# A change to a kernel

A Trainium2 kernel in Tile. Each change is traced through the code before it is run; then its result is given, and at the end why.

## The inputs

The reference program's inputs, by name, type and shape:

~~~text
x: float32 [4, 512, 512]
ctx_1024: float32 [4, 512, 256]
mask_BxS2_bf1: bool [4, 512]
L0_attn_Wq_w: float32 [512, 512]
L0_attn_Wq_b: float32 [512]
L0_attn_Wk_w: float32 [32, 512]
L0_attn_Wk_b: float32 [32]
L0_attn_Wv_w: float32 [32, 512]
L0_attn_Wv_b: float32 [32]
L0_xattn_Wq: float32 [128, 256]
L0_xattn_bq: float32 [128]
L0_xattn_Wk: float32 [128, 256]
L0_xattn_bk: float32 [128]
L0_ffn_gate_up_packed: int32 [2816, 64]
L0_ffn_gate_up_scales: float16 [4, 2816]
L0_ffn_down_packed: int32 [512, 176]
L0_ffn_down_scales: float16 [11, 512]
L1_attn_Wqkv_w: float32 [1536, 512]
L1_attn_Wqkv_b: float32 [1536]
L1_attn_out_w: float32 [512, 512]
L1_attn_out_b: float32 [512]
L1_xattn_Wq: float32 [512, 2048]
L1_xattn_Wk: float32 [256, 1024]
L1_xattn_Wv: float32 [256, 1024]
L1_xattn_Wo: float32 [2048, 512]
L1_ffn_Wr: float32 [32, 512]
L1_ffn_U: float32 [32, 512, 16]
L1_ffn_V: float32 [32, 16, 512]
L1_ffn_attr: float32 [32, 32]
L1_ffn_Wa: float32 [1, 32]
~~~

## The kernel

This version passes the check below. Parts that the changes do not touch are left out, as marked.

~~~python
import heapq
import math
from contextlib import ExitStack, nullcontext
import concourse.bass as bass
import concourse.tile as tile
from concourse import mybir
from concourse.masks import make_identity
from concourse._compat import with_exitstack
F32 = mybir.dt.float32
F32R = mybir.dt.float32r
F16 = mybir.dt.float16
BF16 = mybir.dt.bfloat16
U16 = mybir.dt.uint16
# ... lines 14 to 17 left out
AX = mybir.AxisListType
P = 128
NB = 4
S = 512
D = 512
QT = S // P
KC = D // P
NH = 16
HD = 32
HG = P // HD
CD = 256
CC = CD // P
FI = 1408
NI = FI // P
XH = 128
NS = 32
R = 16
LN_EPS = 1e-5
RMS_EPS = 1e-6
BIG = 1e30
# ... lines 38 to 44 stand in the diff
ADD0, ADD1 = 1, 0
BANKS = {"mm": 5, "sc": 2, "acc": 1}
Y = "acc", "mm", "mm", "mm"
TAGS = {"pj": "mm", "st": "mm"}
LN0, LN1 = 1.5, 1.5
SUMS = 6.5
# ... lines 51 to 62 stand in the diff
        self.tile, self.ops = tile, ops
    def _op(name):
        return lambda self, *a, **k: View(self.tile, self.ops + ((name, a, k),))
    __getitem__, rearrange, bitcast = _op("__getitem__"), _op("rearrange"), _op("bitcast")
    unsqueeze, to_broadcast = _op("unsqueeze"), _op("to_broadcast")
    def real(self):
        got = self.tile.real()
        for name, a, k in self.ops:
            got = getattr(got, name)(*a, **k)
        return got
    def dtype(self):
        got = self.tile.dtype
        for name, a, _ in self.ops:
            got = a[0] if name == "bitcast" else got
        return got
    def box(self):
        got = [(0, n) for n in self.tile.shape]
        for name, a, _ in self.ops:
            if name == "bitcast":
                continue
            if name == "__getitem__":
                for d, i in enumerate(a[0] if isinstance(a[0], tuple) else a):
                    if isinstance(i, slice):
                        lo, hi, _ = i.indices(self.tile.shape[d])
                    else:
                        lo, hi = i, i + 1
                    got[d] = lo, hi
            break
        return tuple(got)
class Tile_:
    def __init__(self, shape, dtype, make, key, cap):
        self.shape, self.dtype, self.make, self.key, self.cap = shape, dtype, make, key, cap
        self.got, self.seen, self.slot = None, [], None
    def real(self):
        if self.got is None:
            self.got = self.make(self.slot)
        return self.got
class Pool_:
    def __init__(self, pool, bufs, n):
        self.pool, self.bufs, self.n = pool, bufs, n
    def tile(self, shape, dtype, **k):
        tag = k.get("tag") or k["name"]
        def make(slot):
            where = {} if slot is None else {"tag": f"{tag}.{slot}", "bufs": 1}
            return self.pool.tile(list(shape), dtype, name=k["name"], **where)
# ... lines 108 to 114 stand in the diff
        self.tasks = []
        for e in ("tensor", "vector", "scalar", "gpsimd", "sync"):
            setattr(self, e, RecordedEngine(self, e))
    def add(self, engine, name, a, k):
        outs = [v for v in (a[0], k.get("accum_out")) if isinstance(v, View)]
        if name == "tensor_tensor_reduce":
# ... lines 121 to 129 stand in the diff
            self.tasks.append(t)
        t.calls.append((name, a, k))
# ... lines 132 to 143 stand in the diff
                keep.append((box, t, w))
                v.tile.seen = keep
class RecordedEngine:
    def __init__(self, rec, engine):
        self.rec, self.engine = rec, engine
    def __getattr__(self, name):
        return lambda *a, **k: self.rec.add(self.engine, name, a, k)
def width(v):
    n = 1
    for lo, hi in v.box()[1:]:
        n *= hi - lo
    return n
def cost(engine, name, outs, ins, k, nth):
    n = width((outs or ins)[0])
    narrow = any(v.dtype() in (U8, U16, F16, BF16) for v in (outs or ins)[:1])
    if engine == "sync" or name == "dma_start":
        lo, hi = (outs or ins)[0].box()[0]
        return 0.65, n * (hi - lo) * (2 if narrow else 4) / 360e3
    if engine == "tensor":
        f = ins[-1].dtype() == F32
# ... lines 164 to 174 stand in the diff
            return 0.04 + n * 0.00083, 0
        return 0.95 if n < 64 else 0.17 + n * 0.00206, 0
    if engine == "scalar":
        accum = k.get("accum_out") is not None
        return 0.05 + n * 0.00083 + 0.093 * max(extra, accum) + 0.135 * accum, 0
    if name == "reciprocal":
# ... lines 181 to 185 left out
    sb = all(v.tile.key[0] != "ps" for v in ins)
# ... lines 187 to 198 left out
def arrange(tasks):
    for t in tasks:
        t.left, t.next, t.start = len(t.preds), [], None
    for t in tasks:
        for p in t.preds:
# ... lines 204 to 210 stand in the diff
                    tile.key, {"n": 0, "lo": 0, "got": set(), "free": [(0.0, i) for i in range(tile.cap)], "wait": []}
                )
                tile.at, tile.tag, tile.live = tag["n"], tag, False
# ... lines 214 to 220 left out
    events, due = [], set()
    def wake(t, e):
        ev = max(t, free[e]), e
        if ev not in due:
            due.add(ev)
            heapq.heappush(events, ev)
    def arm(t):
        est = 0.0
        for p in t.preds:
            est = max(est, p.end + LATENCY[p.engine].get(t.engine, 0.0))
        heapq.heappush(future[t.engine], (est, t.n, t))
        wake(est, t.engine)
    def room(t, now):
        for tile in t.tiles:
            if tile.cap and not tile.live:
                tag = tile.tag
                n = tile.at - tag["lo"] - sum(1 for g in tag["got"] if g < tile.at)
                if len(tag["free"]) <= n:
                    tag["wait"].append(t.engine)
                    return None
                at = sorted(tag["free"])[n if STRICT else 0][0]
# ... lines 242 to 245 left out
    def take(t, now):
# ... lines 247 to 251 left out
                tag["got"].add(tile.at)
# ... lines 253 to 261 left out
        if t.engine == "sync":
            dma["free"] = max(dma["free"], t.end + 0.65) + t.delay
            t.end = dma["free"] + 0.9
            dma["ends"].append(t.end)
            if len(dma["ends"]) >= 8:
                free["sync"] = max(free["sync"], dma["ends"][-8])
        for tile in t.tiles:
            if tile.cap:
                tile.users -= 1
                tile.end = max(tile.end, t.end)
                if not tile.users:
                    heapq.heappush(tile.tag["free"], (tile.end + SLOT, tile.slot))
                    for e in tile.tag["wait"]:
                        wake(tile.end + SLOT, e)
# ... lines 276 to 278 left out
            if not u.left:
                arm(u)
        wake(free[t.engine], t.engine)
# ... lines 282 to 288 stand in the diff
        if now < free[e]:
            continue
        while future[e] and future[e][0][0] <= now:
# ... lines 292 to 299 stand in the diff
            back.append((n, t))
        for b in back:
            heapq.heappush(ready[e], b)
        if got:
            take(got, now)
            done.append(got)
        elif future[e]:
            wake(future[e][0][0], e)
    assert len(done) == len(tasks), (len(done), len(tasks))
    return done
@with_exitstack
def decoder_kernel(ctx: ExitStack, tc: tile.TileContext, a: dict, out: bass.AP):
# ... lines 312 to 314 left out
    def pool(name, bufs, n=None, **k):
        return Pool_(ctx.enter_context(tc.tile_pool(name=name, bufs=bufs or 1, **k)), bufs, n or name)
    base = pool("base", None)
    small = pool("small", 4)
    wp = pool("weights", WBUFS)
    tp_ = pool("tiles", TBUFS)
# ... lines 321 to 329 stand in the diff
    nc.scalar.dma_start(mask8, a["mask_col"])
    scales16 = base.tile([P, 2 * NI * KC], F16, name="scales16")
    nc.scalar.dma_start(scales16, a["gu_cols"])
    scales = base.tile([P, 2 * NI * KC], F32, name="scales")
    ident = base.tile([P, P], F32, name="ident")
    make_identity(real, ident.real())
    identr = base.tile([P, P], F32R, name="identr")
    nc.vector.tensor_copy(identr, ident)
    ones = base.tile([P, HD], F32, name="ones")
# ... lines 339 to 346 left out
    nc.gpsimd.iota(desc_i, pattern=[[-1, NS]], base=NS, channel_multiplier=0)
    desc = base.tile([P, NS], F32, name="desc")
    nc.vector.tensor_copy(desc, desc_i)
# ... lines 350 to 355 stand in the diff
        for j, fn in enumerate(fns):
            clock["n"] += 1
            heapq.heappush(plan, (t0 + (t1 - t0) * (j + 0.5) / len(fns), clock["n"], fn))
    def after(dt, fn):
        put(clock["now"] + dt, clock["now"] + dt, [fn])
    def urgent(n):
        return tc.high_priority(n) if n else nullcontext()
    def f32(t):
        return t.bitcast(F32)
    def T(dt=F32, shape=(P, S), name="t"):
        return tp_.tile(list(shape), dt, tag="t", name=name)
    def pair(shape=(P, S), name="p"):
        return T(F32R, shape, name + "h"), T(F32R, shape, name + "l")
    def psum(tag):
        tag = TAGS.get(tag, tag)
        return ps.tile([P, S], F32, tag=tag, name=tag, bufs=BANKS[tag])
    def mm(dst, pairs, start=True, stop=True):
        for i, (l, r) in enumerate(pairs):
            nc.tensor.matmul(
                dst, lhsT=l, rhs=r, start=start and i == 0, stop=stop and i == len(pairs) - 1
            )
    def three(dst, pairs, start=True, stop=True):
        got = []
        for (lh, ll), (rh, rl) in pairs:
            got += [(lh, rh), (lh, rl), (ll, rh)]
        mm(dst, got, start, stop)
    def at(pr, *ix):
        return pr[0][ix], pr[1][ix]
    def split(pr, src, bias=None, dt=0.3):
        hi, lo = pr
        def high():
          with urgent(UH):
            if bias is None:
                nc.scalar.copy(hi, src)
            else:
                nc.scalar.activation(hi, src, AF.Identity, bias=bias)
        def low():
          with urgent(UL):
            if bias is None:
                nc.vector.tensor_tensor(lo, src, f32(hi), ALU.subtract)
            else:
                nc.vector.scalar_tensor_tensor(lo, src, bias, f32(hi), ALU.add, ALU.subtract)
        after(dt, high)
        after(dt + 0.7, low)
    def split_sbuf(pr, src, dt, act=False):
        hi, lo = pr
        after(dt, lambda: nc.scalar.copy(hi, src) if act else nc.vector.tensor_copy(hi, src))
        after(dt + 0.8, lambda: nc.gpsimd.tensor_tensor(lo, src, f32(hi), ALU.subtract))
    def inv_sqrt(dst, src):
        nc.gpsimd.tensor_tensor(dst, src, mhalf, ALU.pow)
    def add_to_x(t, src):
        nc.vector.tensor_tensor(x[:, t, :], x[:, t, :], src, ALU.add)
    tok = lambda t: slice(t * P, (t + 1) * P)
    ALL = slice(None)
    stored, early = {}, []
    def split_weight(key, src, cols, keep=True, act=False):
        w = wp.tile([P, 2, S], F32R, tag="w", name="w")
        st = T(name="ws")
        nc.sync.dma_start(st if cols is None else st.rearrange("p (c o) -> p c o", c=cols), src)
        split_sbuf((w[:, 0, :], w[:, 1, :]), st, 3.5, act)
        if keep:
            stored[key] = dram.tile([P, 2, S], F32R, name=f"scr_{len(stored)}")
            after(8, lambda: nc.sync.dma_start(f32(stored[key]), f32(w)))
        return w
    def weight(t, key, src, cols=None, keep=False):
        got = {}
        def load():
# ... lines 423 to 435 stand in the diff
        return parts
    def chunks(w):
        return w.rearrange("(c p) o -> p c o", p=P)
    def layernorm_T(t0, t1, b, before=None):
        st = {"hT": [None] * KC, "h": [None] * QT}
        def stats(t):
            if t == 0:
                st["mv"] = small.tile([P, QT, 2], F32, name="mv")
            s6 = small.tile([P, 6], F32, name="s6")
            nc.vector.bn_stats(s6, x[:, b * QT + t, :])
            nc.vector.bn_aggr(st["mv"][:, t, :], s6)
        def rstd():
            var = small.tile([P, QT], F32, name="var")
            nc.vector.tensor_scalar(var, st["mv"][:, :, 1], LN_EPS, None, ALU.add)
            st["rstd"] = small.tile([P, QT], F32, name="rstd")
            inv_sqrt(st["rstd"], var)
        def norm(t):
            h = st["h"][t] = T(name="h")
            nc.vector.tensor_scalar(
                h,
                x[:, b * QT + t, :],
                st["mv"][:, t, 0:1],
                st["rstd"][:, t : t + 1],
                ALU.subtract,
                ALU.mult,
            )
        def turn(c):
            tp = psum("pj")
            for t in range(QT):
                nc.tensor.transpose(tp[:, tok(t)], st["h"][t][:, c * P : (c + 1) * P], ident)
            st["hT"][c] = pair(name="hT")
            split(st["hT"][c], tp)
        m, n = t0 + (t1 - t0) * 0.45, t0 + (t1 - t0) * 0.7
        put(t0, m, [lambda t=t: stats(t) for t in range(QT)])
        put(m, m, [rstd])
        put(m + 0.1, n, [lambda t=t: norm(t) for t in range(QT)])
        put(n, t1, [lambda c=c: turn(c) for c in range(KC)])
        return st["hT"]
    def context(t, b):
        cT = []
        def load(c):
            st = T(name="cst")
            nc.sync.dma_start(st, a["ctxT"][c * P : (c + 1) * P, b * S : (b + 1) * S])
            pr = pair(name="cT")
            split_sbuf(pr, st, 3.5)
            cT.append(pr)
        put(t, t + 1, [lambda c=c: load(c) for c in range(CC)])
        return cT
    def project(t0, t1, w, hT, n, done, tag="pj"):
        pieces(t0, t1, n, lambda k: (w(k), at(hT[k])), done, tag)
    def pieces(t0, t1, n, operands, done, tag="pj", wide=False):
        got = {}
# ... lines 488 to 498 left out
        got = [T(F32R, name="stack") for _ in range(HG)]
# ... lines 500 to 504 left out
        for part in range(2):
# ... lines 506 to 511 left out
    def group(t0, per, u, keys, values, done, on_dve, lead):
        def score(h, t):
            if h == 0 and t == 0:
                u["nm"] = small.tile([P, QT, HG], F32, name="nm")
            sc = psum("sc")
            nc.tensor.matmul(
                sc, lhsT=u["qs"][h][0:M0, tok(t)], rhs=keys(h)[0:M0, :], start=True, stop=True
# ... lines 519 to 521 left out
                    nc.vector.tensor_reduce(u["nm"][:, t, h : h + 1], sc, AX.X, ALU.max, negate=True)
            after(0.3, most)
        def maxima():
            nm = u["nm"]
# ... lines 526 to 528 left out
            def turn():
                tag = TAGS.get("pj", "pj")
                tp = ps.tile([P, S], F32R, tag=tag, name="pjm", bufs=BANKS[tag])
                for t in range(QT):
                    nc.tensor.transpose(
                        tp[0 : 2 * HG, tok(t)],
                        nms[:, t, :, :].rearrange("p h j -> p (h j)"),
                        identr,
                    )
                mT = T(F32R, name="mT")
                after(0.3, lambda: nc.scalar.copy(mT[0 : 2 * HG, :], f32(tp)[0 : 2 * HG, :]))
                for h in range(HG):
                    after(
                        0.9,
                        lambda h=h: nc.sync.dma_start(
                            f32(u["qs"][h])[M0 : M0 + 2, :], f32(mT)[2 * h : 2 * h + 2, :]
                        ),
                    )
            after(1.2, turn)
        u["pT"], u["acc"] = {}, [None] * HG
        def exps(k, h):
# ... lines 550 to 562 left out
            def add():
                if k == 1:
                    u["acc"][h] = T(name="acc")
                first = u["pT"][0, h] if k == 1 else u["acc"][h]
                eng = nc.vector if k == QT - 1 and h < on_dve else nc.gpsimd
                eng.tensor_tensor(u["acc"][h], first, pT, ALU.add)
# ... lines 569 to 584 left out
        def sums():
            pd = psum("pj")
            rows = [u["acc"]] + [[u["pT"][QT - 1, h] for h in range(HG)]] * (on_dve < 0)
            for n, row in enumerate(rows):
                for h in range(HG):
                    nc.tensor.matmul(
                        pd[h * HD : (h + 1) * HD, :],
# ... lines 592 to 596 left out
            done(u["oT"], pd)
        put(
            t0 - lead[0] * per,
            t0 - lead[1] * per,
            [lambda h=h, t=t: score(h, t) for h in range(HG) for t in range(QT)],
        )
        put(t0 - lead[1] * per + 1, t0 - lead[1] * per + 1, [maxima])
        put(t0, t0 + per, [lambda k=k, h=h: exps(k, h) for k in range(QT) for h in range(HG)])
        for k in range(QT):
            e = t0 + per * (4 * k + 5.5) / 16
# ... lines 607 to 612 stand in the diff
    wkv = weight(-25, "kv0", chunks(a["wkv0"]), KC)
    for b in range(NB):
        tb = now + 4 * b * per - (A0 + 0.25) * per
        hT = layernorm_T(tb - (0.25 + LN0) * per, tb - 0.25 * per, b)
        kv = {}
        def turn_values(kv=kv):
            pv = psum("pj")[:, 0 : QT * HD].rearrange("p (k e) -> p k e", k=QT)
            for k in range(QT):
                nc.tensor.transpose(pv[:, k, :], kv["vT"][M0:P, tok(k)], ident[M0:P, M0:P])
            kv["v"] = small.tile([P, QT, HD], F32, name="v", bufs=2)
            nc.vector.tensor_copy(kv["v"], pv)
        def keys_values(pk, kv=kv, turn_values=turn_values):
            ks = kv["ks"] = T(F32R, name="ks")
            nc.gpsimd.memset(f32(ks)[M0:P, :], 1.0)
            nc.scalar.activation(ks[0:M0, :], pk[0:M0, :], AF.Identity, bias=cols[0:M0, 4:5])
            r = slice(HD, 2 * HD)
            after(
# ... lines 630 to 635 left out
            nc.scalar.activation(
                kv["vT"][M0:P, :], pk[M0:P, :], AF.Identity, bias=cols[M0:P, 4:5]
            )
            after(2.5, turn_values)
        project(tb - 0.25 * per, tb, lambda k: wkv(slice(k * P, (k + 1) * P)), hT, KC, keys_values)
        for c in range(KC):
            t0 = now + (4 * b + c) * per
            u = {}
            def queries(pq, u=u, c=c):
                q = pair(name="q")
                split(q, pq, cols[:, c : c + 1], 2.5)
                u["qs"] = stacks(q, (0, 0, 1), 3.6)
            project(
                t0 - A0 * per - W0,
                t0 - A0 * per + W0,
                lambda k, c=c: wq0[k](slice(c * P, (c + 1) * P)),
                hT,
                KC,
                queries,
# ... lines 655 to 668 stand in the diff
                        nc.tensor.transpose(pon[:, tok(t)], oT[:, tok(t)], ident)
                    on = T(name="on")
                    def over():
                        nc.vector.tensor_tensor(
                            on.rearrange("p (g e) -> p g e", e=HD),
                            pon.rearrange("p (g e) -> p g e", e=HD),
                            rd.rearrange("p t h -> p (t h)")
                            .unsqueeze(2)
                            .to_broadcast([P, QT * HG, HD]),
                            ALU.mult,
                        )
                    def add():
                        xc = x[:, b * QT : (b + 1) * QT, c * P : (c + 1) * P]
                        nc.gpsimd.tensor_tensor(
                            xc, xc, on.rearrange("p (t e) -> p t e", t=QT), ALU.add
# ... lines 684 to 718 stand in the diff
            lambda: dve.tensor_scalar(
                w, w, shift, 0xF000, ALU.logical_shift_left, ALU.bitwise_and
            ),
            lambda: dve.tensor_scalar(f, w, 6, 0x3E00, ALU.logical_shift_right, ALU.bitwise_or),
            lambda: dve.tensor_scalar(g, fb, 0.25, -0.25, ALU.min, ALU.add),
# ... lines 724 to 790 stand in the diff
            if t % 2:
                nc.vector.tensor_copy(ys[t], y[t])
            else:
                nc.scalar.copy(ys[t], y[t])
        ss = small.tile([P, QT], F32, name="ss")
        rr = small.tile([P, QT], F32, name="rr")
        def square(t):
            sq = T(name="sq")
            nc.scalar.activation(sq, ys[t], AF.Square, accum_out=ss[:, t : t + 1])
        def root():
            ms = small.tile([P, QT], F32, name="ms")
            nc.vector.tensor_scalar(ms, ss, 1.0 / D, RMS_EPS / 256, ALU.mult, ALU.add)
            inv_sqrt(rr, ms)
        def add(t):
            xt = x[:, b * QT + t, :]
            nc.vector.scalar_tensor_tensor(xt, ys[t], rr[:, t : t + 1], xt, ALU.mult, ALU.add)
        for t in range(QT):
            after(1 + t, lambda t=t: square(t))
            after(8 + t, lambda t=t: add(t))
# ... lines 810 to 816 stand in the diff
        y = {}
        for i in range(NI):
            t0 = tb + i * per
            st = {}
            def silu(pg, st=st):
                st["g"] = T(name="sg")
                nc.scalar.activation(st["g"], pg, AF.Silu, scale=4.0)
            def times(pu, st=st):
                hm = T(name="hm")
                nc.vector.tensor_tensor(hm, st["g"], pu, ALU.mult)
# ... lines 827 to 883 stand in the diff
    def load_bias():
        bias_row["t"] = T(name="outb")
        nc.sync.dma_start(bias_row["t"], a["outb"].to_broadcast([P, D]))
    put(now - 3.2 * per, now - 3.2 * per, [load_bias])
    for b in range(NB):
        tb = now + 4 * b * per - (A1 + 0.2) * per
        hT = layernorm_T(tb - LN1 * per, tb, b)
        def add_bias(t, b=b):
            xt = x[:, b * QT + t, :]
            nc.gpsimd.tensor_tensor(xt, xt, bias_row["t"], ALU.add)
        put(tb + 0.1 * per, tb + 2 * per, [lambda t=t, f=add_bias: f(t) for t in range(QT)])
        wv = [
            weight(
                tb + (0.9 + 0.1 * c) * per,
                ("v1", c),
                a["wqkv1"][c * P : (c + 1) * P, 2 * D : 3 * D],
                keep=True,
            )
            for c in range(KC)
# ... lines 903 to 917 left out
        for c in range(KC):
            t0 = now + (4 * b + c) * per
            u = {}
            for j in range(2):
                n0 = j * D + c * P
                w = weight(
# ... lines 924 to 927 left out
                    keep=True,
# ... lines 929 to 947 left out
            def normalise(w, pd, c=c, oT=oT):
                rd = T(name="rdT")
# ... lines 950 to 974 left out
        for t in range(QT):
            to = te + 0.7 * per * (t + 0.5) / QT
            pieces(
# ... lines 978 to 981 left out
                lambda po, t=t, b=b: add_to_x(b * QT + t, po),
            )
    now += 16 * per
    per = PER_X1
    now += GAP_X1
    for b in range(NB):
        tb = now + NH * b * per
        cT = context(tb - 3.2 * per, b)
        hT = layernorm_T(tb - 1.9 * per, tb - 1.1 * per, b)
# ... lines 991 to 997 left out
        for g in range(4):
            tg = tb + 4 * g * per
            kv = {"k": [None] * 2, "v": [None] * 2}
            wk = weight(
# ... lines 1002 to 1005 left out
                keep=True,
            )
            wv = weight(
# ... lines 1009 to 1012 left out
                keep=True,
# ... lines 1014 to 1043 left out
            for i in range(4):
                h = 4 * g + i
                t0 = tg + i * per
                wq = weight(
# ... lines 1048 to 1051 left out
                    keep=True,
# ... lines 1053 to 1065 left out
                def score(t, u=u, kv=kv, i=i, mk=mk):
                    sc = psum("sc")
                    three(sc, [(at(u["q"], ALL, tok(t)), at(kv["k"][i // 2]))])
                    pe = u["pe"][t] = T(name="pe")
                    nm = small.tile([P, 1], F32, name="nmc", bufs=6)
# ... lines 1071 to 1075 left out
                    den = small.tile([P, 1], F32, name="denc", bufs=6)
# ... lines 1077 to 1080 left out
                def scale(t, u=u):
                    rec = small.tile([P, 1], F32, name="recc", bufs=6)
# ... lines 1083 to 1085 left out
                def turn(k, u=u):
                    tp = psum("st")
                    for t in range(QT):
                        nc.tensor.transpose(
                            tp[:, tok(t)], u["pe"][t][:, k * P : (k + 1) * P], ident
                        )
                    u["pT"][k] = pair(name="pT")
                    split(u["pT"][k], tp)
# ... lines 1094 to 1114 left out
            wo = [
                weight(
# ... lines 1117 to 1119 left out
                    keep=True,
# ... lines 1121 to 1123 left out
            def project_out(t, b=b, oT=oT, wo=wo):
                po = psum("pj")
# ... lines 1126 to 1129 left out
    per = PER_R1
    now += GAP_R1
    r1 = {}
    def prepare():
# ... lines 1134 to 1145 left out
        wr = r1["wr"] = tuple(
            small.tile([P, KC, NS], F32R, name=f"wr{j}", bufs=1) for j in range(2)
# ... lines 1148 to 1160 left out
    def slots(name):
        return small.tile([P, QT, NS], F32, name=name, bufs=2)
# ... lines 1163 to 1173 left out
    for b in range(NB):
        t0 = now + b * per
        hT = layernorm_T(t0 - 2.1 * per, t0 - 1.5 * per, b)
# ... lines 1177 to 1187 left out
        def gates(u=u):
# ... lines 1189 to 1191 left out
            sc = slots("scn")
# ... lines 1193 to 1195 left out
            o1 = first_max(sc, m1, "o1")
# ... lines 1197 to 1215 left out
        def inner(t, u=u, hT=hT):
            pu = psum(("acc", "st")[t % 2])
            three(pu, [(at(hT[c], ALL, tok(t)), wu[c]()) for c in range(KC)])
            gu = u["gu"][t] = T(name="gu")
# ... lines 1220 to 1225 left out
        def turn(c, u=u):
            tp = psum("st")
            for t in range(QT):
                nc.tensor.transpose(tp[:, tok(t)], u["gu"][t][:, c * P : (c + 1) * P], ident)
            u["gT"][c] = pair(name="gT")
            split(u["gT"][c], tp)
        def outer(t, u=u, b=b):
            po = psum("pj")
# ... lines 1234 to 1243 left out
    for key, src, c in early:
# ... lines 1245 to 1255 left out
    done = arrange(nc.tasks)
# ... lines 1257 to 1266 left out
def _layout(i):
# ... lines 1268 to 1276 left out
    got = {
        "x": i["x"],
        "ctxT": i["ctx_1024"].reshape(NB * S, CD).T,
        "mask_row": mask,
        "mask_col": mask.reshape(NB * QT, P).T,
        "cols": np.concatenate(
# ... lines 1283 to 1290 left out
        ),
        "outb": i["L1_attn_out_b"][None],
        "wq0": i["L0_attn_Wq_w"].T,
# ... lines 1294 to 1300 stand in the diff
        "wqkv1": i["L1_attn_Wqkv_w"].T,
        "wout1": i["L1_attn_out_w"].T,
        "xwq1": i["L1_xattn_Wq"],
# ... lines 1304 to 1307 left out
        "wu1": i["L1_ffn_U"].transpose(1, 0, 2).reshape(D, NS * R),
        "wrv1": i["L1_ffn_V"].reshape(NS * R, D),
# ... lines 1310 to 1326 left out
~~~

## The check

Each version is built for the chip and then run in the instruction-level simulator with its race detector on. The run must end, and the outputs must be finite and agree with the reference within bounds. A version can fail by a data race, a semaphore race, a deadlock, NaN or inf, wrong values, a read of memory that it has not written, or a refusal by the build. The simulator fills memory that was never written with NaN and refuses most reads of bytes that still belong to an earlier tile. Tile gives a tile its slot at its first write; tiles of one tag take their slots in the order in which the code first writes them, while other ready work may be reordered; a deadlock over slots is found when the kernel is built.

## Change 1, to the kernel above

~~~diff
--- before.py
+++ after.py
@@ -38,7 +38,8 @@
 TBUFS = 57
 WBUFS = 11
 START = 45.0
-PER_L0, PER_X0, PER_FF, PER_F1, PER_L1, PER_X1, PER_R1 = 16.5, 19.5, 7.8, 6.1, 22.5, 13.5, 25.0
+DQ = 100.0
+PER_L0, PER_X0, PER_F1, PER_L1, PER_X1, PER_R1 = 16.5, 12.5, 6.1, 22.5, 13.5, 25.0
 GAP_FF, GAP_L1, GAP_X1, GAP_R1 = 2.0, 14.0, 20.0, 50.0
 A0, A1 = 2.8, 2.2
 BL0, BL1 = (2.0, 1.0), (1.5, 0.6)
@@ -51,12 +52,17 @@
 OUT1 = 2.4
 UM, UE, UH, UL = 0, 0, 0, 0
 STRICT = False
+WARM = 0
+LOOK = {"tensor": 99999, "vector": 99999, "scalar": 99999, "gpsimd": 99999, "sync": 99999}
+T_X0, PER_A0 = 10.0, 60.0
+EARLY = "v1", "qk1", "o1"
+ACT_JIT = True
+EVAC = "AA01"
 PIN = "tensor", "vector", "scalar", "gpsimd", "sync"
 DEBUG = None
 W0, W1, WV, WO = 5.0, 0, 0, 0
-ACT_EARLY = True
+ACT_EARLY = False
 LEAD_FF = 8.0
-LEAD_DQ = 18.0
 M0 = 96
 class View:
     def __init__(self, tile, ops=()):
@@ -108,7 +114,7 @@
         return View(Tile_(shape, dtype, make, (self.n, tag), k.get("bufs", self.bufs)))
 class Task:
     def __init__(self, n, engine):
-        self.n, self.engine, self.calls, self.preds, self.tiles = n, engine, [], set(), set()
+        self.n, self.engine, self.calls, self.preds, self.tiles = n, engine, [], {}, {}
         self.time = self.delay = 0.0
 class Recorder:
     def __init__(self):
@@ -121,9 +127,10 @@
             outs.append(a[-1])
         ins = [v for v in a[1:] + tuple(k.values()) if isinstance(v, View)]
         ins = [v for v in ins if not any(v is o for o in outs)]
-        q0 = outs[0].box()[0][0] if name == "matmul" else 0
+        q0, q1 = outs[0].box()[0] if outs else (0, 0)
         last = self.tasks[-1] if self.tasks else None
-        if q0 and last.engine == "tensor":
+        beside = name == "matmul" and q1 - q0 == HD and last and last.engine == "tensor"
+        if beside and outs[0].tile in last.tiles:
             t = last
         else:
             t = Task(len(self.tasks), engine)
@@ -132,12 +139,13 @@
         t.time, t.delay = cost(engine, name, outs, ins, k, len(t.calls))
         for views, w in ((ins, False), (outs, True)):
             for v in views:
-                t.tiles.add(v.tile)
+                t.tiles[v.tile] = True
                 box, keep = v.box(), []
+                assert w or v.tile.seen or v.tile.key[1] == "ident", (v.tile.key, name)
                 for b, u, uw in v.tile.seen:
                     meet = all(p < r and q < s for (p, s), (q, r) in zip(b, box))
                     if meet and (w or uw) and u is not t:
-                        t.preds.add(u)
+                        t.preds[u] = True
                     inside = all(q <= p and s <= r for (p, s), (q, r) in zip(b, box))
                     if not (w and inside):
                         keep.append((b, u, uw))
@@ -164,11 +172,11 @@
         if name == "transpose":
             return n * (2 if f else 1) / 2400 + 0.002, 0
         if nth > 1 or f:
-            return 0.854 + 0.025 * nth, 0
+            n = n / 2400 * (4 if f else 1)
+            return n + 0.025 * nth + (nth - 1) // 4 * n, 0
         return n / 2400 * (1 if n >= 256 else 4) + 0.002, 0
     if ins:
         n = min(n, width(ins[0])) if name == "reciprocal" else max(n, width(ins[0]))
-    n = min(n, 512)
     extra = sum(width(v) == 1 for v in ins[1:]) + (k.get('accum_out') is not None) * 0
     if engine == "gpsimd":
         if name == "memset":
@@ -204,7 +212,7 @@
             p.next.append(t)
     tags = {}
     for t in tasks:
-        for tile in sorted(t.tiles, key=id):
+        for tile in t.tiles:
             if tile.cap and not hasattr(tile, "users"):
                 tile.users, tile.end = 0, 0.0
                 tag = tags.setdefault(
@@ -282,7 +290,7 @@
     for t in tasks:
         if not t.left:
             arm(t)
-    done = []
+    done, low = [], 0
     while events:
         now, e = heapq.heappop(events)
         due.remove((now, e))
@@ -292,8 +300,14 @@
             _, n, t = heapq.heappop(future[e])
             heapq.heappush(ready[e], (n, t))
         back, got = [], None
+        while low < len(tasks) and tasks[low].start is not None:
+            low += 1
         while ready[e]:
             n, t = heapq.heappop(ready[e])
+            if n > low + LOOK[e]:
+                back.append((n, t))
+                wake(now + 0.3, e)
+                break
             if room(t, now):
                 got = t
                 break
@@ -321,9 +335,8 @@
     dram = pool("scratch", None, space=bass.MemoryType.DRAM)
     ps = pool("ps", 1, space=PSUM)
     x = base.tile([P, NB * QT, D], F32, name="x")
-    for b in range(NB):
-        for t in range(QT):
-            nc.sync.dma_start(x[:, b * QT + t, :], a["x"][b, t * P : (t + 1) * P, :])
+    for t in range(QT):
+        nc.sync.dma_start(x[:, t, :], a["x"][0, t * P : (t + 1) * P, :])
     cols = base.tile([P, 19], F32, name="cols")
     nc.scalar.dma_start(cols, a["cols"])
     mask8 = base.tile([P, NB * QT], U8, name="mask8")
@@ -350,6 +363,10 @@
     nc.vector.tensor_copy(scales, scales16)
     maskf = base.tile([P, NB * QT], F32, name="maskf")
     nc.vector.tensor_copy(maskf, mask8)
+    if WARM:
+        wm = View(Tile_((P, S), F32, lambda slot: ps.pool.tile([P, S], F32, name="warm", tag="sc.0", bufs=1), ("ps", "warm"), None))
+        for n in range(WARM):
+            nc.tensor.matmul(wm[:, 0:P], lhsT=ident, rhs=ident, start=True, stop=True)
     plan = []
     clock = {"now": 0.0, "n": 0}
     def put(t0, t1, fns):
@@ -423,13 +440,10 @@
             if key in stored:
                 got["w"] = wp.tile([P, 2, S], F32R, tag="w", name="w")
                 nc.sync.dma_start(f32(got["w"]), f32(stored[key]))
-            elif key[0] == "ff":
-                got["w"] = wp.tile([P, 2, S], F32R, tag="w", name="w")
-                dequant(key[1], key[2], got["w"])
             else:
-                got["w"] = split_weight(key, src, cols, keep)
+                got["w"] = split_weight(key, src, cols, keep, act=ACT_JIT and keep)
         put(t, t, [load])
-        if keep:
+        if keep and key[0] in EARLY:
             early.append((key, src, cols))
         def parts(sl=ALL):
             return got["w"][:, 0, sl], got["w"][:, 1, sl]
@@ -607,6 +621,63 @@
             put(e, e, [lambda k=k: weigh(k)])
         e = t0 + per + SUMS
         put(e, e, [sums])
+    for b in range(1, NB):
+        put(
+            -12 + b,
+            -12 + b,
+            [
+                lambda b=b: nc.sync.dma_start(
+                    x[:, b * QT : (b + 1) * QT, :], a["x"][b].rearrange("(t p) d -> p t d", p=P)
+                )
+            ],
+        )
+    mixing = {}
+    wx = weight(T_X0 - 5, ("x0",), chunks(a["wx0"]), CC)
+    for b in range(NB):
+        t0 = T_X0 + b * PER_A0
+        cT = context(t0 - 6, b)
+        u = {"qk": [None] * 2, "at": [None] * QT}
+        def both(pq, j, u=u):
+            u["qk"][j] = pair(name="qk")
+            split(u["qk"][j], pq, cols[:, 5 + j : 6 + j], 1.3)
+        for j in range(2):
+            project(
+                t0 + 1.5 * j,
+                t0 + 1.5 * j,
+                lambda k, j=j: wx(slice(k * 2 * P + j * P, k * 2 * P + (j + 1) * P)),
+                cT,
+                CC,
+                lambda pq, j=j, both=both: both(pq, j),
+            )
+        def energies(t, u=u):
+            sc = psum("sc")
+            three(sc, [(at(u["qk"][0], ALL, tok(t)), at(u["qk"][1]))])
+            nm = small.tile([P, 1], F32, name="nmx")
+            e = u["at"][t] = T(name="at")
+            den = small.tile([P, 1], F32, name="den")
+            rec = small.tile([P, 1], F32, name="rec")
+            after(
+                0.5, lambda: nc.vector.tensor_reduce(nm, sc, AX.X, ALU.max, negate=True)
+            )
+            after(
+                1.3, lambda: nc.scalar.activation(e, sc, AF.Exp, bias=nm, accum_out=den)
+            )
+            after(2.2, lambda: nc.vector.reciprocal(rec, den))
+            after(2.4, lambda: nc.vector.tensor_scalar(e, e, rec, None, ALU.mult))
+        def turn(k, u=u, b=b):
+            tp = psum("st")
+            for t in range(QT):
+                nc.tensor.transpose(tp[:, tok(t)], u["at"][t][:, k * P : (k + 1) * P], ident)
+            aT = pair(name="aT")
+            split(aT, tp)
+            mixing[b, k] = dram.tile([P, 2, S], F32R, name=f"mix_{b}_{k}")
+            for e in range(2):
+                after(
+                    2 + e,
+                    lambda e=e: nc.sync.dma_start(f32(mixing[b, k])[:, e, :], f32(aT[e])),
+                )
+        put(t0 + 4.5, t0 + 7.5, [lambda t=t, f=energies: f(t) for t in range(QT)])
+        put(t0 + 10, t0 + 13, [lambda k=k, f=turn: f(k) for k in range(QT)])
     now = START
     per = PER_L0
     wq0 = [weight(-24 + c, ("q0", c), a["wq0"][c * P : (c + 1) * P, :]) for c in range(KC)]
@@ -655,14 +726,15 @@
             )
             def turn_back(oT, pd, b=b, c=c):
                 dT = T(name="dT")
+                d4 = T(name="d4")
                 after(1.0, lambda: nc.scalar.copy(dT, pd))
+                after(1.6, lambda: nc.sync.dma_start(d4[0:HG, :], dT[0:P:HD, :]))
                 rd = small.tile([P, QT, HG], F32, name="rd")
                 def sums_back():
-                    pdn = psum("pj")
+                    pdn = psum("pj")[:, 0 : QT * HG].rearrange("p (t h) -> p t h", t=QT)
                     for t in range(QT):
-                        nc.tensor.transpose(pdn[:, tok(t)], dT[:, tok(t)], ident)
-                    ds = pdn.rearrange("p (t h e) -> p t h e", t=QT, h=HG)[:, :, :, 0]
-                    after(0.5, lambda: nc.vector.reciprocal(rd, ds))
+                        nc.tensor.transpose(pdn[:, t, :], d4[0:HG, tok(t)], ident[0:HG, 0:HG])
+                    after(0.5, lambda: nc.vector.reciprocal(rd, pdn))
                 def weighted_back():
                     pon = psum("pj")
                     for t in range(QT):
@@ -684,35 +756,36 @@
                         )
                     after(0.8, over)
                     after(1.8, add)
-                after(2.5, sums_back)
-                after(3.2, weighted_back)
+                after(4.5, sums_back)
+                after(4.6, weighted_back)
             group(
                 t0, per, u, lambda h, kv=kv: kv["ks"], lambda h, k, kv=kv: kv["v"][:, k, :], turn_back, ADD0, BL0
             )
     now += 16 * per
-    def dequant(i, j, r):
-        w = T(U16, name="dw")
-        sc = T(F16, name="dsc")
-        if j < 2:
-            o = slice(j * FI + i * P, j * FI + (i + 1) * P)
-            for c in range(KC):
-                nc.sync.dma_start(
-                    w[:, c * P : (c + 1) * P],
-                    a["gu_packed"][c * HD : (c + 1) * HD, o]
-                    .unsqueeze(1)
-                    .to_broadcast([HD, 4, P]),
-                )
+    def dequant(i, down):
+        w = T(U16, (P, 2 * S), name="dw")
+        if down:
+            n = slice(0, S)
             nc.sync.dma_start(
-                sc.rearrange("p (c o) -> p c o", c=KC),
-                a["gu_scales"][:, o].unsqueeze(0).to_broadcast([P, KC, P]),
-            )
+                w[:, n],
+                a["dn_packed"][i * HD : (i + 1) * HD, :].unsqueeze(1).to_broadcast([HD, 4, D]),
+            )
+            sc = T(F16, name="dsc")
+            nc.sync.dma_start(sc, a["dn_scales"][i : i + 1, :].to_broadcast([P, D]))
         else:
-            nc.sync.dma_start(
-                w,
-                a["dn_packed"][i * HD : (i + 1) * HD, :].unsqueeze(1).to_broadcast([HD, 4, D]),
-            )
-            nc.sync.dma_start(sc, a["dn_scales"][i : i + 1, :].to_broadcast([P, D]))
-        f, g, v = T(U16, name="df"), T(BF16, name="dg"), T(name="dv")
+            n = slice(0, 2 * S)
+            for j in range(2):
+                for c in range(KC):
+                    nc.sync.dma_start(
+                        w[:, j * S + c * P : j * S + (c + 1) * P],
+                        a["gu_packed"][
+                            c * HD : (c + 1) * HD, j * FI + i * P : j * FI + (i + 1) * P
+                        ]
+                        .unsqueeze(1)
+                        .to_broadcast([HD, 4, P]),
+                    )
+        f, g = T(U16, (P, 2 * S), name="df"), T(BF16, (P, 2 * S), name="dg")
+        w, f, g = w[:, n], f[:, n], g[:, n]
         fb = f.bitcast(BF16)
         dve = nc.vector
         steps = [
@@ -724,67 +797,39 @@
             lambda: dve.tensor_tensor(g, fb, g, ALU.add),
             lambda: dve.tensor_scalar(w, w, 0x8000, None, ALU.bitwise_and),
             lambda: dve.tensor_tensor(w, w, g.bitcast(U16), ALU.bitwise_or),
-            lambda: dve.tensor_tensor(v, w.bitcast(BF16), sc, ALU.mult),
         ]
-        for n, step in enumerate(steps):
-            after(5 + 0.9 * n, step)
-        after(12, lambda: nc.scalar.copy(r[:, 0, :], v))
-        after(
-            13, lambda: nc.gpsimd.tensor_tensor(r[:, 1, :], v, f32(r)[:, 0, :], ALU.subtract)
-        )
-        if j == 2:
-            stored["ff", i, 2] = dram.tile([P, 2, S], F32R, name=f"ff_{i}")
-            after(17, lambda: nc.sync.dma_start(f32(stored["ff", i, 2]), f32(r)))
-            return
-        if j == 0:
-            stored["gu", i] = dram.tile([P, 2, S], F32R, name=f"gu_{i}")
-        plain = T(F32R, name="plain")
-        after(12.5, lambda: nc.scalar.copy(plain, w.bitcast(BF16)))
-        after(16, lambda: nc.sync.dma_start(f32(stored["gu", i])[:, j, :], f32(plain)))
+        for k, step in enumerate(steps):
+            after(5 + 0.9 * k, step)
+        key = "dn" if down else "gu", i
+        stored[key] = dram.tile([P, 2, S], F32R, name=f"{key[0]}_{i}")
+        r = {}
+        def parts():
+            r["r"] = wp.tile([P, 2, S], F32R, tag="w", name="w")
+            if down:
+                v = T(name="dv")
+                dve.tensor_tensor(v, w.bitcast(BF16), sc, ALU.mult)
+                nc.scalar.copy(r["r"][:, 0, :], v)
+                nc.gpsimd.tensor_tensor(r["r"][:, 1, :], v, f32(r["r"])[:, 0, :], ALU.subtract)
+            else:
+                nc.scalar.copy(r["r"].rearrange("p j o -> p (j o)"), w.bitcast(BF16))
+        after(11, parts)
+        after(13, lambda: nc.sync.dma_start(f32(stored[key]), f32(r["r"])))
     per = PER_X0
-    wx = weight(now - 1.9 * per, "x0", chunks(a["wx0"]), CC)
     for b in range(NB):
         t0 = now + b * per
-        cT = context(t0 - 1.7 * per, b)
-        u = {"qk": [None] * 2, "at": [None] * QT, "aT": [None] * QT}
-        def both(pq, j, u=u):
-            u["qk"][j] = pair(name="qk")
-            split(u["qk"][j], pq, cols[:, 5 + j : 6 + j])
-        for j in range(2):
-            project(
-                t0 - (1.35 - 0.15 * j) * per,
-                t0 - (1.2 - 0.15 * j) * per,
-                lambda k, j=j: wx(slice(k * 2 * P + j * P, k * 2 * P + (j + 1) * P)),
-                cT,
-                CC,
-                lambda pq, j=j, both=both: both(pq, j),
-            )
-        def energies(t, u=u):
-            sc = psum("sc")
-            three(sc, [(at(u["qk"][0], ALL, tok(t)), at(u["qk"][1]))])
-            nm = small.tile([P, 1], F32, name="nmx")
-            nc.vector.tensor_reduce(nm, sc, AX.X, ALU.max, negate=True)
-            e = u["at"][t] = T(name="at")
-            den = small.tile([P, 1], F32, name="den")
-            nc.scalar.activation(e, sc, AF.Exp, bias=nm, accum_out=den)
-            rec = small.tile([P, 1], F32, name="rec")
-            nc.vector.reciprocal(rec, den)
-            nc.vector.tensor_scalar(e, e, rec, None, ALU.mult)
-        def turn(k, u=u):
-            tp = psum("st")
-            for t in range(QT):
-                nc.tensor.transpose(tp[:, tok(t)], u["at"][t][:, k * P : (k + 1) * P], ident)
-            u["aT"][k] = pair(name="aT")
-            split(u["aT"][k], tp)
-        put(t0 - 0.9 * per, t0 - 0.5 * per, [lambda t=t, f=energies: f(t) for t in range(QT)])
-        put(t0 - 0.25 * per, t0 + 0.05 * per, [lambda k=k, f=turn: f(k) for k in range(QT)])
-        hT = layernorm_T(t0 - 0.6 * per, t0 - 0.1 * per, b)
-        def mix(t, u=u, b=b, hT=hT):
+        aT = [None] * KC
+        def load(k, aT=aT, b=b):
+            aT[k] = pair(name="aT")
+            for e in range(2):
+                nc.sync.dma_start(f32(aT[k][e]), f32(mixing[b, k])[:, e, :])
+        put(t0 - 0.9 * per, t0 - 0.3 * per, [lambda k=k, f=load: f(k) for k in range(KC)])
+        hT = layernorm_T(t0 - 1.3 * per, t0 - 0.05 * per, b)
+        def mix(t, b=b, hT=hT, aT=aT):
             po = psum(("acc", "st")[t % 2])
-            three(po, [(at(hT[c], ALL, tok(t)), at(u["aT"][c])) for c in range(KC)])
-            add_to_x(b * QT + t, po)
-        put(t0 + 0.2 * per, t0 + 0.95 * per, [lambda t=t, f=mix: f(t) for t in range(QT)])
-    now += NB * per
+            three(po, [(at(hT[c], ALL, tok(t)), at(aT[c])) for c in range(KC)])
+            after(2.4, lambda: add_to_x(b * QT + t, po))
+        put(t0, t0 + per, [lambda t=t, f=mix: f(t) for t in range(QT)])
+    now += NB * per + 2
     def rms_add(b, y):
         ys = [T(name="y") for _ in range(QT)]
         for t in range(QT):
@@ -810,7 +855,7 @@
         after(6, root)
     ff0 = now
     for b in range(NB):
-        per = PER_F1 if b else PER_FF
+        per = PER_F1
         tb = now
         now += NI * per + GAP_FF
         hT = layernorm_T(tb - 14, tb - 2, b)
@@ -827,57 +872,49 @@
                 hs = st["hs"] = pair(name="hs")
                 after(1.0, lambda: nc.scalar.copy(hs[0], hm))
                 after(1.6, lambda: nc.gpsimd.tensor_tensor(hs[1], hm, f32(hs[0]), ALU.subtract))
-            if b == 0:
-                ws = [
-                    weight(t0 + (0, 0.5, 1.6)[j] * per - LEAD_DQ, ("ff", i, j), None)
-                    for j in range(3)
-                ]
-                wd = ws[2]
-                for j in range(2):
-                    project(
-                        t0 + j * per / 2,
-                        t0 + (j + 1) * per / 2,
-                        lambda k, w=ws[j]: w(slice(k * P, (k + 1) * P)),
-                        hT,
-                        KC,
-                        (silu, times)[j],
-                        tag=("sc", "pj")[j],
-                    )
-            else:
-                wgu = weight(t0 - LEAD_FF, ("gu", i), None)
-                wd = weight(t0 + 1.6 * per - LEAD_FF, ("ff", i, 2), None)
-                def part(j, c, w=wgu, i=i, st=st, hT=hT, silu=silu, times=times):
-                    p = psum(("sc", "pj")[c % 2])
-                    vals = w(slice(c * P, (c + 1) * P))[j]
-                    mm(p, [(vals, hT[c][0]), (vals, hT[c][1])])
-                    n = (j * NI + i) * KC + c
-                    s = scales[:, n : n + 1]
-                    if c == 0:
-                        st[j] = T(name="gu")
-                    def scaled():
-                        if c == 0:
-                            nc.scalar.activation(st[j], p, AF.Copy, scale=s)
-                        else:
-                            nc.vector.scalar_tensor_tensor(
-                                st[j], p, s, st[j], ALU.mult, ALU.add
-                            )
-                    after(0.4, scaled)
-                    if c == KC - 1:
-                        after(1.2, lambda: (silu, times)[j](st[j]))
-                put(
-                    t0,
-                    t0 + per,
-                    [lambda j=j, c=c, f=part: f(j, c) for c in range(KC) for j in range(2)],
-                )
+            wgu = weight(t0 - LEAD_FF, ("gu", i), None)
+            wd = weight(t0 + 1.6 * per - LEAD_FF, ("dn", i), None)
+            def part(j, c, w=wgu, i=i, st=st, hT=hT, silu=silu, times=times):
+                p = psum(("sc", "pj")[c % 2])
+                vals = w(slice(c * P, (c + 1) * P))[j]
+                mm(p, [(vals, hT[c][0]), (vals, hT[c][1])])
+                n = (j * NI + i) * KC + c
+                s = scales[:, n : n + 1]
+                way = EVAC[c]
+                if way == "A":
+                    st[j, c] = T(name="gu")
+                def scaled():
+                    if way == "A":
+                        nc.scalar.activation(st[j, c], p, AF.Copy, scale=s)
+                    else:
+                        to = st[j, int(way)]
+                        nc.vector.scalar_tensor_tensor(to, p, s, to, ALU.mult, ALU.add)
+                after(0.4, scaled)
+                if c == KC - 1:
+                    if EVAC.count("A") == 2:
+                        one, two = (st[j, n] for n in range(KC) if EVAC[n] == "A")
+                        after(
+                            1.2,
+                            lambda: nc.gpsimd.tensor_tensor(one, one, two, ALU.add),
+                        )
+                    after(1.2, lambda: (silu, times)[j](st[j, 0]))
+            put(
+                t0,
+                t0 + per,
+                [lambda j=j, c=c, f=part: f(j, c) for c in range(KC) for j in range(2)],
+            )
             def outer(t, i=i, st=st, w=wd, y=y):
                 if i == 0:
                     y[t] = psum(Y[t])
                 three(y[t], [(at(st["hs"], ALL, tok(t)), w())], i == 0, i == NI - 1)
-            o = t0 + (OUT1 if b else 1.6) * per
+            o = t0 + OUT1 * per
             put(o, o + per, [lambda t=t, f=outer: f(t) for t in range(QT)])
-        f = tb + (NI + (OUT1 if b else 1.6)) * per + 0.1
+        f = tb + (NI + OUT1) * per + 0.1
         put(f, f, [lambda b=b, y=y: rms_add(b, y)])
-    ff_rest = ff0 + NI * PER_FF, now - 40
+    ff_rest = ff0 + NI * per, now - 40
+    for i in range(NI):
+        t = DQ + (ff0 + NI * per - 45 - DQ) * i / NI
+        put(t, t, [lambda i=i: dequant(i, False), lambda i=i: dequant(i, True)])
     per = PER_L1
     now += GAP_L1
     bias_row = {}
@@ -1294,7 +1331,6 @@
         "wkv0": np.concatenate([kw, kw, kw, i["L0_attn_Wv_w"].T], axis=1),
         "wx0": np.concatenate([i["L0_xattn_Wq"].T, i["L0_xattn_Wk"].T], axis=1),
         "gu_packed": halves(i["L0_ffn_gate_up_packed"]).T,
-        "gu_scales": i["L0_ffn_gate_up_scales"],
         "gu_cols": i["L0_ffn_gate_up_scales"].reshape(KC, 2 * NI, P).transpose(2, 1, 0).reshape(P, -1),
         "dn_packed": halves(i["L0_ffn_down_packed"]).T,
         "dn_scales": i["L0_ffn_down_scales"],
~~~

### Trace

1. The hunks, in order.
 - Constants: PER_FF and LEAD_DQ go; DQ, WARM, LOOK, T_X0, PER_A0, EARLY, ACT_JIT and EVAC come.
 - Recorder: `preds` and `tiles` become dicts, the matmul merge rule changes, and an assert on reads appears.
 - Cost model and arrange: times, iteration order and a lookahead window.
 - Setup: x batch 0 is loaded at the start, batches 1 to 3 at plan times -12+b. The WARM block is added.
 - `weight`: the "ff" branch goes, and only keys in EARLY enter `early`.
 - Cross attention 0 scores move ahead of layer 0 and go to DRAM `mix_b_k`.
 - Layer 0 denominators: new tile `d4`, a strided DMA and 4-row transposes into 16 columns of a "pj" bank.
 - `dequant`: gate and up share a [P, 1024] tile; results go to DRAM `gu_i` and `dn_i`.
 - Mixing reloads `mix_b_k`. FF uses one path for all batches, with EVAC. The `gu_scales` input goes.

2. Does the recorder still see each dependency? `t.preds[u] = True` and `t.tiles[v.tile] = True` keep the same members; `len(t.preds)` and the loops work on dicts. A merge now needs a 32-partition output, a tensor task as `last`, and `outs[0].tile in last.tiles`. It only joins the newest task, and `u is not t` prevents a self edge. An unmerged matmul still gets edges by box overlap. Closed.

3. LOOK is 99999 per engine. `n > low + LOOK[e]` needs more than 99999 tasks; it stays false for a kernel of this size. With `WARM = 0`, the warm block records nothing.

4. Who writes x before its read? Batch 0 is recorded directly. Batch 1 is at -11, batch 3 at -9. Layer 0's layernorm for b=1 starts at 45 + 66 - 3.05*16.5 - 1.75*16.5 = 31.8. Destination `x[:, b * QT : (b + 1) * QT, :]` is [128,4,512], and the source `"(t p) d -> p t d"` has that shape. Each box covers its four token tiles.

5. The moved scores, b=0, t0=10. `wx` loads at 5 and splits at 8.5 and 9.3. Context loads run from 4 to 5, their splits end near 9. Projections are at 10 and 11.5. Their bias splits come 1.3 and 2.0 later, so by about 13.5, before energies at 14.5+0.375. The last energies call is at 17.125 and its normalise at 19.5; the first turn is at 20.375. For b=3 every time shifts by 180: turns end near 203, DRAM writes near 206. `b=b`, `u=u` bind per batch; `sc`, `nm`, `e`, `den`, `rec` are locals of each call. Maxima read PSUM on Vector, exponentials on Scalar; no Pool access to PSUM.

6. Can the mixing reload come before its write? Layer 0 ends at 45+264=309; the b=0 loads start near 298 against writes near 23 to 26, and b=3 loads near 335 against 206. The views `f32(mixing[b, k])[:, e, :]` agree on both sides, so recorder edges exist. The Trainium skill states that a DMA reading what another wrote needs the first's completion semaphore; Tile generates that from the DRAM tile's accesses. The score uses only context and weights, not x, so moving it does not alter its value.

7. Does the mix read finished x? Layernorm for b=3 starts at 346.5-16.25=330.25. The last layer 0 group has sums at 315.5, then 4.6 and 1.8 more, near 322. It is recorded earlier. `add_to_x` comes 2.4 after each mix. "acc" mixes are 6.25 apart, longer than 2.4. A mix near 310.6 may have to wait for layer 0's last "acc" tile, whose release does not depend on that mix.

8. `d4`: `dT[0:P:HD, :]` takes partitions 0, 32, 64, 96. `pd` rows h*32 to h*32+31 hold head h's sum through the `ones` weights, so four rows suffice. The destination is `d4[0:HG, :]`, and only those rows are read. The box (0,128) for the source is conservative. The step is in dim 0, where the Trainium skill's SBUF page says partitions come from; the one-row step there binds compute engines, and this is a DMA.

9. Transposes: input [4,128], identity [4,4], output `pdn[:, t, :]` [128,4], fp32 in and out. Four calls fill 16 columns, and nothing accumulates in that bank, so the cleared written-bits of PSUM do no harm. `reciprocal(rd, pdn)` has [128,4,4] on both sides. Times: DMA at +1.6, transposes at +4.5, reciprocal at +5.0, `over` at 4.6+0.8=5.4. The read follows the write.

10. Dequant. `w`, `f`, `g` are 1024*2 = 2048 bytes, equal to a [P,512] F32 tile, so tag "t" slots do not grow. Gate and up DMA fills j=0..1, c=0..3: columns 0 to 1023, complete. Down fills and uses only 0:512, since `w, f, g = w[:, n], ...`. The last step at 5+0.9*n with n up to about 6 is near 10.4, then parts at 11 and the store at 13. `"dn" if down else "gu", i` parses as a tuple, matching `("gu", i)`. `r["r"]` is written before the store.

11. Are they stored before loading? ff0 is 309+50+2=361. Dequant i is at 100 + 25.7*i: 100, 229 for i=5, 357 for i=10, stores at 113, 242, 370. Loads of "gu": 353, 383.5, 414. Each follows; "dn" loads are later still.

12. FF, EVAC "AA01". c=0 creates `st[j, 0]`, c=1 `st[j, 1]`; c=2 adds into the first, c=3 into the second. After c=3, the Pool add of two SBUF tiles and `silu` or `times` are both at +1.2, with the Pool add put first. Scaled writes are at +0.4. Slice c*P of half j matches dequant column j*S+c*P. All four chunk products enter the sum once, with scale column `(j * NI + i) * KC + c`. Batch 0 now takes the scale path the other batches already took.

13. Just-in-time weights. Keys outside EARLY that are called with `keep=True` are split at first use: hi at +3.5, lo at +4.3, then the store at +8, and reloaded a batch later (216 for X1). Leads in the X1 `weight` calls are in left-out lines; a lead shorter than 4.3 would trip the new assert or read early. That stays undecided.

14. Slots: `room` holds back enough free slots for earlier tiles, and recorded order fits tag "t" if at most 57 "t" tiles live at once. The new layer 0 load is `d4`, some score tiles and about eight dequant tiles; the full count rests on left-out lines.

15. No fault follows from the printed lines. The riskiest new access is the four-row transpose of `d4`, closed by the DMA at +1.6 that writes exactly `d4[0:HG, :]`; residual doubt is in slot pressure and unseen weight leads. The forecast is a pass.

Verdict before the run: it passes the check (chance of passing: 75 in 100).

### Result

The version passed the check.

## Why change 1 passed

A near version read memory that it had not written, or went out of bounds:

~~~text
RuntimeError: Attempt to read data for sbuf tensor cTl_298 (id: 73) accessed memory that's uninitialized
~~~

From that version to this one:

~~~diff
--- before.py
+++ after.py
@@ -142,4 +142,5 @@
                 t.tiles[v.tile] = True
                 box, keep = v.box(), []
+                assert w or v.tile.seen or v.tile.key[1] == "ident", (v.tile.key, name)
                 for b, u, uw in v.tile.seen:
                     meet = all(p < r and q < s for (p, s), (q, r) in zip(b, box))
@@ -635,5 +636,5 @@
     for b in range(NB):
         t0 = T_X0 + b * PER_A0
-        cT = context(t0 - 4, b)
+        cT = context(t0 - 6, b)
         u = {"qk": [None] * 2, "at": [None] * QT}
         def both(pq, j, u=u):
~~~

The place whose times differ between the two versions is the context copy for the moved scores. `context` puts two loads over one unit, at t+0.25 and t+0.75. `split_sbuf(pr, st, 3.5)` writes hi 3.5 later and lo 4.3 later. `project` reads both halves at t0.

With `context(t0 - 6, b)` and t0=10, loads are at 4.25 and 4.75, hi at 7.75 and 8.25, lo at 8.55 and 9.05. All precede 10.

With `context(t0 - 4, b)`, loads are at 6.25 and 6.75 and lo at 10.55 and 11.05, after the first projection's reads at 10. The second, at 11.5, would have been in time. The message names `cTl_298`, the low half. The reading matmul is not named; it is likely one of a first projection.

The rule comes from the code: the recorder takes edges only from `v.tile.seen`, earlier accesses, so a read recorded before its write gets no edge to it. The added line `assert w or v.tile.seen or v.tile.key[1] == "ident"` refuses such a read of a wholly untouched tile. It supplies no order; the lead of 6 does. The simulator message shows what the shorter lead causes; the chip was not run.

The trace in hindsight. The forecast was right. Step 5 decided it: its "their splits end near 9" recounts to 9.05, against projections at 10, exactly the margin the near version lost. Step 15 nevertheless named the `d4` transpose as riskiest.

Step 10 is false in "n up to about 6 is near 10.4": the list holds six steps, so the index reaches 5 and the last step is at 9.5, still before parts at 11.

Steps 7, 13 and 14 rested partly on left-out lines: the last "acc" tile, the weight leads and the slot total. The pass settles that no lead was short enough to read unwritten bytes in the run and that the slots did not deadlock.

To carry over. When a load moves to a new place in a plan where the recorder draws edges only from earlier accesses, add up load time plus the delay of the last split half, and compare it with the first reader's time.
